# A change to a kernel

A Trainium2 kernel in raw Bass. Each change is traced through the code before it is run; then its result is given, and at the end why.

## The inputs

From the reference program:

~~~python
kernel_name = 'mk_lm_tower_d2_tok_ids1024_r4_1f61da'
~~~

The reference program's inputs, by name, type and shape:

~~~text
x: int32 [8, 256]
L0_tok_head_weight_proj: float32 [256, 256]
L0_tok_head_weight: float32 [256, 5002]
L0_tok_tail_weight_proj_0: float32 [256, 64]
L0_tok_tail_weight_0: float32 [64, 15000]
L0_tok_tail_weight_proj_1: float32 [256, 16]
L0_tok_tail_weight_1: float32 [16, 30000]
L0_attn_Wq: float32 [4, 256, 256]
L0_attn_bq: float32 [4, 256]
L0_attn_Wk: float32 [4, 256, 256]
L0_attn_bk: float32 [4, 256]
L0_attn_Wv: float32 [4, 256, 256]
L0_attn_bv: float32 [4, 256]
L0_attn_Wo: float32 [4, 256, 256]
L0_attn_bo: float32 [4, 256]
L0_attn_ln1_s: float32 [4, 256]
L0_attn_ln1_b: float32 [4, 256]
L0_attn_W1: float32 [4, 256, 1024]
L0_attn_b1: float32 [4, 1024]
L0_attn_W2: float32 [4, 1024, 256]
L0_attn_b2: float32 [4, 256]
L0_attn_ln2_s: float32 [4, 256]
L0_attn_ln2_b: float32 [4, 256]
L0_ffn_Ws1: float32 [256, 128]
L0_ffn_Ws2: float32 [128, 256]
L0_ffn_W1: float32 [8, 256, 128]
L0_ffn_W2: float32 [8, 128, 256]
L0_ffn_Wr: float32 [256, 8]
L1_attn_Wq: float32 [16, 16, 16]
L1_attn_Wp: float32 [256, 256]
L1_attn_bp: float32 [256]
L1_ffn_gate_weight: float32 [64, 256]
L1_ffn_e_bias: float32 [64]
L1_ffn_w1: float32 [64, 128, 256]
L1_ffn_w2: float32 [64, 256, 128]
L1_ffn_w3: float32 [64, 128, 256]
L1_ffn_shared_gate: float32 [256, 256]
L1_ffn_shared_up: float32 [256, 256]
L1_ffn_shared_down: float32 [256, 256]
~~~

## The kernel

This version passes the check below. Parts that the changes do not touch are left out, as marked.

~~~python
import numpy as np
import concourse.bass as bass
from concourse import mybir
from contextlib import ExitStack
F32 = mybir.dt.float32
BF16 = mybir.dt.bfloat16
I32 = mybir.dt.int32
U32 = mybir.dt.uint32
ALU = mybir.AluOpType
ACT = mybir.ActivationFunctionType
AX = mybir.AxisListType
P = 128
# ... lines 13 to 15 left out
NT = T // P
CH = 512
NC = T // CH
# ... lines 19 to 46 left out
def normalise(dve, chain, src, stats, mv, veps, eps, veps_ready, rstd_ready, rstd_count, rstd, dst, carrier):
# ... lines 48 to 55 left out
    dve.tensor_scalar(veps[:, 0:n], mv[:, 0:n, 1], eps, None, ALU.add).then_inc(veps_ready, 1)
    dve.wait_ge(rstd_ready, rstd_count)
    for j in range(n):
        last = dve.tensor_scalar(dst[:, j, :], src[:, j, :], mv[:, j, 0:1], rstd[:, j:j + 1],
                                 ALU.subtract, ALU.mult)
    return last
def embed_phase(nc, ctx0, g, a):
    ctx = ExitStack()
    with nc.cleanup_on_exit(), ctx:
# ... lines 65 to 77 left out
        veps = sb("e_veps", [P, TPC])
        rstd = sb("e_rstd", [P, TPC])
        mhalf = sb("e_mhalf", [P, TPC])
# ... lines 81 to 94 left out
        s_ve = sem("e_veps_ready")
        s_rs = sem("e_rstd_ready")
# ... lines 97 to 113 left out
        def _(pool):
            make_identity(nc, ident, s_id, pool)
            pool.memset(g["ones"][:, :], 1.0)
            pool.memset(mhalf[:, :], -0.5).then_inc(s_mh, 1)
            pool.wait_ge(s_idx, 1)
            pool.wait_ge(s_mh, 1)
            def norm(c):
                pool.wait_ge(s_ve, c + 1)
                pool.tensor_tensor(rstd[:, :], veps[:, :], mhalf[:, :], ALU.pow).then_inc(s_rs, 1)
# ... lines 123 to 136 left out
        def _(dve):
# ... lines 138 to 144 left out
            for c in range(NC):
# ... lines 146 to 149 left out
                normalise(dve, chain, hc, stats, mv, veps, 1e-5, s_ve, s_rs, c + 1, rstd, xn, g["carrier"]).then_inc(s_xn, 1)
        @block.tensor
        def _(pe):
# ... lines 153 to 162 left out
            def xn_transposed(c):
                pe.wait_ge(s_xn, c + 1)
                if c:
                    pe.wait_ge(s_xc, c)
                to_columns(pe, pX, xn, ident).then_inc(s_xt, 1)
            rows_transposed(0)
            for t in range(NT):
# ... lines 170 to 179 left out
                if t % TPC == LATE and t > TPC:
                    xn_transposed(t // TPC - 1)
            xn_transposed(NC - 1)
# ... lines 183 to 203 left out
def normaliser(dve, chain, last_stats, h, stats, mv, veps, eps, veps_ready, rstd_ready, rstd):
# ... lines 205 to 208 left out
    dve.tensor_scalar(veps[:, :], mv[:, :, 1], eps, None, ALU.add).then_inc(veps_ready, 1)
    dve.wait_ge(rstd_ready, 1)
    def rows_scaled(c, dst):
        for j in range(TPC):
            t = c * TPC + j
            last = dve.tensor_scalar(dst[:, j, :], h[:, t, :], mv[:, t, 0:1], rstd[:, t:t + 1], ALU.subtract, ALU.mult)
# ... lines 215 to 230 left out
def blocks_phase(nc, ctx0, g, a):
    ctx = ExitStack()
    with nc.cleanup_on_exit(), ctx:
# ... lines 234 to 270 left out
        veps = sb("b_veps", [P, TPC])
        rstd = sb("b_rstd", [P, TPC])
        mhalf = sb("b_mhalf", [P, TPC])
# ... lines 274 to 294 left out
        s_ve = sem("b_veps_ready")
        s_rs = sem("b_rstd_ready")
# ... lines 297 to 505 left out
        def _(pool):
            pool.memset(mhalf[:, :], -0.5).then_inc(s_mh, 1)
# ... lines 508 to 510 left out
            with pool.Fori(0, ITEMS) as i:
                for j in range(2):
                    pool.wait_ge(s_ve, 2 * i + j + 1)
                    pool.tensor_tensor(rstd[:, :], veps[:, :], mhalf[:, :], ALU.pow).then_inc(s_rs, 1)
# ... lines 515 to 518 left out
        def _(dve):
# ... lines 520 to 522 left out
            def body(s, l):
# ... lines 524 to 533 left out
                if ln1(s):
                    n += 1
                    dve.wait_ge(s_n, 2 * NC * l + n)
                    last = normalise(dve, chain, pN, stats, mv, veps, 1e-6, s_ve, s_rs, 2 * NC * l + n, rstd, xn[0], g["carrier"])
# ... lines 538 to 540 left out
                if ln2(s):
                    n += 1
                    dve.wait_ge(s_n, 2 * NC * l + n)
                    last = normalise(dve, chain, pN, stats, mv, veps, 1e-6, s_ve, s_rs, 2 * NC * l + n, rstd, xn[1], g["carrier"])
# ... lines 545 to 588 left out
def shared0_phase(nc, ctx0, g, a):
    ctx = ExitStack()
    with ctx:
# ... lines 592 to 603 left out
        veps = sb("f_veps", [P, NT])
        rstd = sb("f_rstd", [P, NT])
        mhalf = sb("f_mhalf", [P, NT])
# ... lines 607 to 625 left out
        s_ve = sem("f_veps_ready")
        s_rs = sem("f_rstd_ready")
# ... lines 628 to 641 left out
        s_c = sem("f_count_done")
# ... lines 643 to 649 left out
        def _(pe):
# ... lines 651 to 654 left out
            def xn_transposed(c):
                pe.wait_ge(s_xn, c + 1)
                if c:
                    pe.wait_ge(s_x, c)
                to_columns(pe, pR, xn, ident).then_inc(s_r, 1)
            xn_transposed(0)
            for c in range(NC):
# ... lines 662 to 676 left out
                if c + 1 < NC:
                    xn_transposed(c + 1)
# ... lines 679 to 685 left out
            pe.matmul(pL[:, 0:1], g["ones"][:, :], most[:, :], start=True, stop=True).then_inc(s_c, 1)
        @block.scalar
        def _(act):
            def x_copied(c):
                act.wait_ge(s_r, c + 1)
                for k in range(KD):
                    last = act.activation(XT[:, k, c * CH:(c + 1) * CH], pR[k][:, :], ACT.Copy)
                last.then_inc(s_x, 1)
            x_copied(0)
            for c in range(NC):
# ... lines 696 to 699 left out
                if c + 1 < NC:
                    x_copied(c + 1)
# ... lines 702 to 704 left out
        def _(pool):
            pool.memset(mhalf[:, :], -0.5).then_inc(s_mh, 1)
            pool.wait_ge(s_mh, 1)
            pool.wait_ge(s_ve, 1)
            pool.tensor_tensor(rstd[:, :], veps[:, :], mhalf[:, :], ALU.pow).then_inc(s_rs, 1)
        @block.vector
        def _(dve):
# ... lines 712 to 719 left out
            rows_scaled = normaliser(dve, chain, last, h, stats, mv, veps, 1e-5, s_ve, s_rs, rstd)
# ... lines 721 to 745 left out
            dve.wait_ge(s_c, 1)
# ... lines 747 to 810 left out
            with dve.If(any_routed > 0):
                dve.sem_inc(s_ha, 1)
                with dve.Fori(0, EXPERTS0) as e:
                    dve.tensor_copy(pe_col[:, :], prob[:, :, bass.ds(e, 1)]).then_inc(s_pr, 1)
                    dve.wait_ge(s_pr, e + 1)
                    for c in range(NC):
                        dve.wait_ge(s_re, NC * e + c + 1)
                        dve.tensor_tensor(act2[:, :], relu[:, :], relu[:, :], ALU.mult).then_inc(s_sq, 1)
                        dve.wait_ge(s_d, NC * e + c + 2)
                        for j in range(TPC):
                            t = c * TPC + j
                            last = dve.scalar_tensor_tensor(h[:, t, :], pD[:, j, :], pe_col[:, t:t + 1], h[:, t, :],
                                                            ALU.mult, ALU.add)
                        last.then_inc(s_ha, 1)
                        dve.wait_ge(s_ha, NC * e + c + 2)
                dve.nop()
HEADS = 16
DH = 16
SEQS = T // SEQ
SPLIT = 3
LEFT = (0, 0, 1, 1, 0, 2, 1, 2)
RIGHT = (0, 1, 0, 1, 2, 0, 2, 1)
QUAD = 4
HW = P // QUAD
PACKS = 3
def queries_phase(nc, ctx0, g, a):
    ctx = ExitStack()
    with ctx:
        def sb(name, shape, dt=F32):
            return ctx.enter_context(nc.sbuf_tensor(name, shape, dt))
        def pb(name, shape, dt=F32):
            return ctx.enter_context(nc.psum_tensor(name, shape, dt))
        def sem(name):
            return ctx.enter_context(nc.semaphore(name))
        ident, h, qn = g["ident"], g["h"], g["qn"]
        wq = sb("q_wq", [P, KD, P])
        stats = sb("q_stats", [P, NT, 6])
        mv = sb("q_mv", [P, NT, 2])
        veps = sb("q_veps", [P, NT])
        rstd = sb("q_rstd", [P, NT])
        mhalf = sb("q_mhalf", [P, NT])
        xn = sb("q_xn", [P, 2, TPC, D])
        xT = sb("q_xT", [P, 2, KD, CH])
        part = sb("q_part", [P, 2, SPLIT, KD, CH], BF16)
        rest = sb("q_rest", [P, KD, CH])
        pR = [pb(f"q_pR{i}", [P, CH]) for i in range(KD)]
        pQ = [pb(f"q_pQ{i}", [P, CH]) for i in range(KD)]
        pN = [pb(f"q_pN{i}", [P, 2, D]) for i in range(2)]
        s_z = sem("q_weights_zeroed")
        s_w = sem("q_weights_loaded")
        s_c = sem("q_constants_made")
        s_dve = sem("q_dve_steps")
        s_ve = sem("q_veps_ready")
        s_rs = sem("q_rstd_ready")
        s_xn = sem("q_xn_ready")
        s_r = sem("q_xn_transposed")
        s_x = sem("q_xT_ready")
        s_q = sem("q_projected")
        s_n = sem("q_rows_projected")
        s_p1 = sem("q_part1_ready")
        s_r1 = sem("q_rest_ready")
        s_p2 = sem("q_part2_ready")
        s_p3 = sem("q_part3_ready")
        s_ne = sem("q_rows_ready")
        s_st = [sem(f"q_parts{i}_stored") for i in range(2)]
        block = ctx.enter_context(nc.Block())
        @block.sync
        def _(sp):
            sp.wait_ge(s_z, 1)
            for hd in range(HEADS):
                p0 = hd % 8 * DH
                sp.dma_start(wq[p0:p0 + DH, hd // 8, p0:p0 + DH], a["wq1"][hd]).then_inc(s_w, 16)
            for c in range(NC):
                sp.wait_ge(s_p3, c + 1)
                for i in range(SPLIT):
                    sp.dma_start(g["qparts"][i].rearrange("(k p) t -> p k t", p=P)[:, :, c * CH:(c + 1) * CH],
                                 part[:, c % 2, i, :, :]).then_inc(s_st[c % 2], 16)
            for i in range(2):
                sp.wait_ge(s_st[i], 16 * SPLIT * NC // 2)
        @block.gpsimd
# ... lines 891 to 904 stand in the diff
            pe.wait_ge(s_w, 16 * HEADS)
            def xn_transposed(c):
                pe.wait_ge(s_xn, c + 1)
                if c:
                    pe.wait_ge(s_x, c)
# ... lines 910 to 917 stand in the diff
                for k in range(KD):
                    last = pe.matmul(pQ[k][:, :], wq[:, k, :], xT[:, c % 2, k, :], start=True, stop=True)
                last.then_inc(s_q, 1)
                if c:
                    pe.wait_ge(s_ne, c)
                for j in range(TPC):
                    for k in range(KD):
# ... lines 925 to 930 stand in the diff
                act.wait_ge(s_r, c + 1)
                if c >= 2:
                    act.wait_ge(s_n, c - 1)
                for k in range(KD):
                    last = act.activation(xT[:, c % 2, k, :], pR[k][:, :], ACT.Copy)
# ... lines 936 to 943 stand in the diff
                for k in range(KD):
                    last = act.activation(part[:, c % 2, 0, k, :], pQ[k][:, :], ACT.Copy)
# ... lines 946 to 951 stand in the diff
            dve.tensor_copy(g["ident_b"][:, :], ident[:, :]).then_inc(s_dve, 1)
            chain.n += 1
            for t in range(NT):
                last = dve.bn_stats(stats[:, t, :], h[:, t, :])
            rows_scaled = normaliser(dve, chain, last, h, stats, mv, veps, 1e-5, s_ve, s_rs, rstd)
            rows_scaled(0, xn[:, 0, :, :]).then_inc(s_xn, 1)
            for c in range(NC):
                if c + 1 < NC:
                    if c >= 1:
                        dve.wait_ge(s_r, c)
                    rows_scaled(c + 1, xn[:, (c + 1) % 2, :, :]).then_inc(s_xn, 1)
                dve.wait_ge(s_p1, c + 1)
                if c:
                    dve.wait_ge(s_p3, c)
                for k in range(KD):
                    last = dve.tensor_tensor(rest[:, k, :], pQ[k][:, :], part[:, c % 2, 0, k, :], ALU.subtract)
                last.then_inc(s_r1, 1)
                dve.wait_ge(s_n, c + 1)
                for i in range(2):
                    last = dve.tensor_copy(qn[:, c * TPC + 2 * i:c * TPC + 2 * i + 2, :, :],
                                           pN[i][:, :, :].rearrange("p a (h d) -> p a h d", d=DH))
                last.then_inc(s_ne, 1)
                dve.wait_ge(s_p2, c + 1)
                dve.wait_ge(s_r1, c + 1)
                dve.tensor_tensor(part[:, c % 2, 2, :, :], rest[:, :, :], part[:, c % 2, 1, :, :], ALU.subtract).then_inc(s_p3, 1)
            dve.wait_ge(s_ne, NC)
def attention_phase(nc, ctx0, g, a):
    ctx = ExitStack()
    with ctx:
        def sb(name, shape, dt=F32):
            return ctx.enter_context(nc.sbuf_tensor(name, shape, dt))
        def pb(name, shape, dt=F32):
            return ctx.enter_context(nc.psum_tensor(name, shape, dt))
        def sem(name):
            return ctx.enter_context(nc.semaphore(name))
        ident, h, qn, sel = g["ident"], g["h"], g["qn"], g["sel"]
        NTS = SEQ // P
        QUADS = HEADS // QUAD
        wp = sb("a_wp", [P, KD, D])
        bp = sb("a_bp", [1, D])
        one = sb("a_one", [1, P])
        left = sb("a_left", [P, PACKS, HEADS, SEQ], BF16)
        right = sb("a_right", [P, PACKS, HEADS, SEQ], BF16)
        qs = sb("a_qs", [P, PACKS, NTS, HEADS, HW])
        nmax = sb("a_nmax", [P, NTS, HEADS])
        nrest = sb("a_nrest", [P, NTS, HEADS])
        npart = sb("a_npart", [P, NTS, P], BF16)
        nT = sb("a_nT", [P, PACKS, SEQ], BF16)
        ET = sb("a_ET", [P, 4, NTS, SEQ])
        OT = sb("a_OT", [P, 2, SEQ])
        rrec = sb("a_rrec", [P, QUADS, NTS, QUAD])
        y = sb("a_y", [P, NTS, D])
        yT = sb("a_yT", [P, KD, SEQ])
        pA = [pb(f"a_pA{i}", [P, NTS, SEQ]) for i in range(2)]
        pB = [pb(f"a_pB{i}", [P, NTS, SEQ]) for i in range(2)]
        pO = [pb(f"a_pO{i}", [P, SEQ]) for i in range(2)]
        pR = pb("a_pR", [P, NTS, P])
        pC = pb("a_pC", [P, KD, SEQ])
        pM = pC[:, 0, :].bitcast(BF16)[:, 0:SEQ]
        pH = pC[:, :, :].rearrange("p k t -> p (k t)").rearrange("p (n d) -> p n d", d=D)
        s_w = sem("a_weights_loaded")
        s_one = sem("a_constants_made")
        s_pk = [sem(f"a_packs{i}_loaded") for i in range(PACKS)]
        s_qs = sem("a_qs_ready")
        s_s = sem("a_scores_done")
        s_m = sem("a_max_ready")
        s_nr = sem("a_max_parts_ready")
        s_sp = sem("a_max_rest_ready")
        s_nt = sem("a_max_transposed")
        s_nte = sem("a_maxT_ready")
        s_b = sem("a_shifted_done")
        s_e = sem("a_exp_ready")
        s_o = sem("a_heads_done")
        s_ot = sem("a_quad_copied")
        s_r = sem("a_quad_transposed")
        s_rr = sem("a_sums_inverted")
        s_y = sem("a_y_ready")
        s_yt = sem("a_y_transposed")
        s_yte = sem("a_yT_ready")
        s_p = sem("a_projected")
# ... lines 1032 to 1177 left out
                    if hd in (5, 9, 13):
                        quad_copied(i, l, hd // QUAD - 1)
                    if i and hd == 1:
                        quad_copied(i - 1, l, QUADS - 1)
                    if i and hd == 6:
                        y_copied(i - 1, l)
                if i < SEQS - 1:
                    maxima_copied(i + 1, l)
            maxima_copied(0, 0)
            sequences(act, body)
            quad_copied(SEQS - 1, 0, QUADS - 1)
            y_copied(SEQS - 1, 0)
        @block.vector
        def _(dve):
            def maximum(i, l, hd):
                dve.wait_ge(s_s, HEADS * (PACKS * l + i) + hd + 1)
                dve.tensor_reduce(nmax[:, :, hd], pA[hd % 2][:, :, :], AX.X, ALU.max, negate=True).then_inc(s_m, 1)
            def split(i, l):
                n = PACKS * l + i
                dve.wait_ge(s_m, HEADS * (n + 1))
                if i:
                    dve.wait_ge(s_nt, n)
                dve.tensor_copy(npart[:, :, 0:HEADS], nmax[:, :, :]).then_inc(s_nr, 1)
                dve.wait_ge(s_nr, 3 * n + 1)
                dve.tensor_tensor(nrest[:, :, :], nmax[:, :, :], npart[:, :, 0:HEADS], ALU.subtract).then_inc(s_sp, 1)
                dve.wait_ge(s_sp, n + 1)
                dve.tensor_copy(npart[:, :, HEADS:2 * HEADS], nrest[:, :, :]).then_inc(s_nr, 1)
                dve.wait_ge(s_nr, 3 * n + 2)
                dve.tensor_tensor(npart[:, :, 2 * HEADS:SPLIT * HEADS], nrest[:, :, :], npart[:, :, HEADS:2 * HEADS], ALU.subtract)\
                    .then_inc(s_nr, 1)
            def divide(i, l, k):
                n = QUADS * (PACKS * l + i) + k
                quad = pR[:, :, :].rearrange("p t (g c) -> p t g c", c=HW)
                dve.wait_ge(s_r, n + 3)
                dve.reciprocal(rrec[:, k, :, :], quad[:, :, :, DH]).then_inc(s_rr, 1)
                dve.wait_ge(s_rr, n + 1)
                if k == 0 and i:
                    dve.wait_ge(s_yt, PACKS * l + i)
                dve.tensor_tensor(y[:, :, k * QUAD * DH:(k + 1) * QUAD * DH].rearrange("p t (g d) -> p t g d", d=DH),
                                  quad[:, :, :, 0:DH], rrec[:, k, :, :].unsqueeze(3).to_broadcast([P, NTS, QUAD, DH]), ALU.mult)\
                    .then_inc(s_y, 1)
            def add(i, l):
                n = PACKS * l + i
                dve.wait_ge(s_p, n + 1)
                rows = h[:, NTS * i:NTS * (i + 1), :] if isinstance(l, int) else h[:, bass.ds(NTS * n, NTS), :]
                dve.tensor_tensor(rows, rows, pH[:, :, :], ALU.add).then_inc(s_h, 1)
            def body(i, l):
                for hd in range(HEADS):
                    if i < SEQS - 1 and hd < HEADS - 1:
                        if hd == 0:
                            maximum(i + 1, l, 0)
                        maximum(i + 1, l, hd + 1)
                        if hd == HEADS - 2:
                            split(i + 1, l)
                    if hd in (7, 11, 15):
                        divide(i, l, hd // QUAD - 1)
                    if i and hd == 3:
                        divide(i - 1, l, QUADS - 1)
                    if i and hd == 9:
                        add(i - 1, l)
            dve.wait_ge(s_one, 4)
            dve.sem_inc(s_y, 1)
            for i in range(2):
                dve.sem_inc(s_r, 1)
            for i in range(4):
                dve.sem_inc(s_o, 1)
            for hd in range(HEADS):
                maximum(0, 0, hd)
            split(0, 0)
            sequences(dve, body)
            divide(SEQS - 1, 0, QUADS - 1)
            add(SEQS - 1, 0)
            dve.wait_ge(s_h, SEQS)
NEXP = 64
TOPK = 8
CAP = 256
NG = 8
TG = 4
EPG = NEXP // NG
ROUTE_SCALE = 2.5
# ... lines 1258 to 1264 stand in the diff
def router_phase(nc, ctx0, g, a):
    ctx = ExitStack()
    with ctx:
        def sb(name, shape, dt=F32):
            return ctx.enter_context(nc.sbuf_tensor(name, shape, dt))
        def pb(name, shape, dt=F32):
            return ctx.enter_context(nc.psum_tensor(name, shape, dt))
        def sem(name):
            return ctx.enter_context(nc.semaphore(name))
        ident, h, idx, ones_b, before = (g[n] for n in ("ident", "h", "idx", "ones_b", "before"))
        gate = sb("m_gate", [P, KD, NEXP])
        sgate = sb("m_sgate", [P, KD, KS * P])
        sup = sb("m_sup", [P, KD, KS * P])
        sdown = sb("m_sdown", [P, KS, D])
        ebias = sb("m_ebias", [P, NEXP])
        hc = sb("m_hc", [P, TPC, D])
        stats = sb("m_stats", [P, NT, 6])
        mv = sb("m_mv", [P, NT, 2])
        veps = sb("m_veps", [P, NT])
        rstd = sb("m_rstd", [P, NT])
        mhalf = sb("m_mhalf", [P, NT])
        mvc = sb("m_mvc", [P, TPC, 2])
        rstdc = sb("m_rstdc", [P, TPC])
        xn = sb("m_xn", [P, TPC, D])
        xT = sb("m_xT", [P, KD, CH])
        lower = sb("m_lower", [P, NG, NG])
        first_i = sb("m_first_i", [P, NEXP], I32)
        first = sb("m_first", [P, NEXP])
        tok_i = sb("m_tok_i", [P, NT], I32)
        tok = sb("m_tok", [P, NT])
        zeros = sb("m_zeros", [P, ST])
        score = sb("m_score", [P, TPC, NEXP])
        sfc = sb("m_sfc", [P, TPC, NEXP])
        top2 = sb("m_top2", [P, TPC * NG, 8])
        gs = sb("m_gs", [P, TPC, NG])
        gt = sb("m_gt", [P, TPC, NG * NG])
        eq = sb("m_eq", [P, TPC, NG * NG])
        eql = sb("m_eql", [P, TPC, NG * NG])
        rank = sb("m_rank", [P, TPC * NG])
        keep = sb("m_keep", [P, TPC * NG])
        kept = sb("m_kept", [P, TPC, NEXP])
        cand = sb("m_cand", [P, TPC, NEXP])
        v8 = sb("m_v8", [P, TPC, 8])
        rest = sb("m_rest", [P, TPC, NEXP])
        M = sb("m_M", [P, TPC, NEXP])
        Mb = sb("m_Mb", [P, TPC, NEXP], BF16)
        w = sb("m_w", [P, TPC, NEXP])
        wsum = sb("m_wsum", [P, TPC])
        wsum2 = sb("m_wsum2", [P, TPC])
        wrec = sb("m_wrec", [P, TPC])
        wfull = sb("m_wfull", [P, TPC, NEXP])
        valid = sb("m_valid", [P, TPC, NEXP])
        slot = sb("m_slot", [P, TPC, NEXP])
        slot1 = sb("m_slot1", [P, TPC, NEXP])
        wv = sb("m_wv", [P, TPC, NEXP])
        s8 = sb("m_s8", [P, TPC, TOPK])
        v8b = sb("m_v8b", [P, TPC * TOPK], BF16)
        kall = sb("m_kall", [1, NT + 1])
        kcnt = sb("m_kcnt", [1, TPC])
        some = sb("m_some", [1, TPC, TOPK])
        mch = sb("m_mch", [P, NEXP])
        cum = [sb("m_cum", [P, NEXP]), g["taken"][:, 0:NEXP]]
        sg = sb("m_sg", [P, KS, CH])
        sgg = sb("m_sgg", [P, KS, CH])
        hid = sb("m_hid", [P, KS, CH])
        pR = [pb(f"m_pR{i}", [P, CH]) for i in range(KD)]
        pGF = pb("m_pGF", [P, 2, TPC, NEXP])
        pG = pGF[:, 0, :, :]
        pF = pGF[:, 1, 0, 0:TPC * TOPK]
        pP = pb("m_pP", [P, TPC, NEXP])
        pA = [pb(f"m_pA{i}", [P, CH]) for i in range(2 * KS)]
        s_w = sem("m_weights_loaded")
        s_z = sem("m_zeros_made")
        s_zd = sem("m_list_zeroed")
        s_c = sem("m_constants_made")
        s_cc = sem("m_constants_cast")
        s_dve = sem("m_dve_steps")
        s_ve = sem("m_veps_ready")
        s_rs = sem("m_rstd_ready")
        s_xn = sem("m_xn_ready")
# ... lines 1345 to 1385 left out
        def _(pool):
            pool.memset(zeros[:, :], 0.0).then_inc(s_z, 1)
            pool.memset(mhalf[:, :], -0.5).then_inc(s_c, 1)
            pool.memset(ones_b[:, :], 1.0).then_inc(s_c, 1)
            pool.memset(before[:, :], 1.0).then_inc(s_c, 1)
            pool.memset(lower[:, :, :], 1.0).then_inc(s_c, 1)
            pool.wait_ge(s_c, 4)
            pool.affine_select(out=before[:, :], in_=before[:, :], compare_op=ALU.is_gt, fill=0.0, base=0,
                               pattern=[[1, P]], channel_multiplier=-1).then_inc(s_c, 1)
            pool.affine_select(out=lower[:, :, :], in_=lower[:, :, :], compare_op=ALU.is_gt, fill=0.0, base=0,
                               pattern=[[1, NG], [-1, NG]], channel_multiplier=0).then_inc(s_c, 1)
            pool.iota(first_i[:, :], [[CAP, NEXP]], base=1, channel_multiplier=0).then_inc(s_c, 1)
            pool.iota(tok_i[:, :], [[P, NT]], base=0, channel_multiplier=1).then_inc(s_c, 1)
            pool.wait_ge(s_zd, 16)
            pool.wait_ge(s_cc, 2)
            pool.wait_ge(s_ve, 1)
            pool.tensor_tensor(rstd[:, :], veps[:, :], mhalf[:, :], ALU.pow).then_inc(s_rs, 1)
            for t in range(NT):
# ... lines 1404 to 1406 left out
                def scatter(q):
                    for k in range(q * KSTEP, (q + 1) * KSTEP):
# ... lines 1409 to 1418 left out
            total = pool.value_load(g["kwait"][0:1, NT:NT + 1], min_val=NT * 16 * KSTEP, max_val=NT * 16 * TOPK)
            pool.wait_ge(s_sl, total)
        @block.tensor
        def _(pe):
            pe.wait_ge(s_c, 8)
# ... lines 1424 to 1484 left out
        def _(dve):
            dve.wait_ge(s_c, 8)
# ... lines 1487 to 1501 left out
            dve.tensor_scalar(veps[:, :], mv[:, :, 1], 1e-5, None, ALU.add).then_inc(s_ve, 1)
            dve.wait_ge(s_rs, 1)
            XLINKS, LINKS = 1, 25
            def rows_normalised(l, chain):
                dve.tensor_copy(mvc[:, :, :], mv[:, bass.ds(l * TPC, TPC), :])
                dve.tensor_copy(rstdc[:, :], rstd[:, bass.ds(l * TPC, TPC)])
# ... lines 1508 to 1519 left out
            def body(l, opening, last_chunk):
# ... lines 1521 to 1579 left out
                link(dve.tensor_reduce(kcnt[:, :], some[:, :, :].rearrange("o t (q s) -> o t q s", s=KSTEP)[:, :, :, 0], AX.X, ALU.add))
                link(dve.tensor_scalar(kcnt[:, :], kcnt[:, :], 1.0, None, ALU.max))
                dve.tensor_scalar(kall[:, bass.ds(l * TPC, TPC)], kcnt[:, :], 16.0 * KSTEP, None, ALU.mult)
# ... lines 1583 to 1614 left out
def experts_phase(nc, ctx0, g, a):
    ctx = ExitStack()
    with ctx:
# ... lines 1618 to 1623 left out
        ident, taken, ones_b, before = g["ident"], g["taken"], g["ones_b"], g["before"]
# ... lines 1625 to 1658 left out
        s_c = sem("x_chosen_counted")
# ... lines 1660 to 1725 left out
        def _(pe):
            pe.matmul(pX[0][:, 0:P], taken[:, :], ones_b[:, :], start=True, stop=True).then_inc(s_c, 1)
# ... lines 1728 to 1796 left out
        def _(dve):
# ... lines 1798 to 1803 left out
            dve.wait_ge(s_c, 1)
# ... lines 1805 to 1830 left out
def combine_phase(nc, ctx0, g, a, out):
    ctx = ExitStack()
    with ctx:
# ... lines 1834 to 1849 left out
        def _(pool):
            for t in range(NT):
# ... lines 1852 to 1855 left out
                def gather(q):
                    for k in range(q * KSTEP, (q + 1) * KSTEP):
# ... lines 1858 to 1886 left out
        def _(act):
            for t in range(NT):
                gathered = act.value_load(g["kwait"][0:1, t:t + 1], min_val=16 * KSTEP, max_val=NT // RINGX * 16 * TOPK)
# ... lines 1890 to 1912 left out
    g["before"] = ctx.enter_context(nc.sbuf_tensor("before", [P, P], BF16))
# ... lines 1914 to 1975 left out
~~~

## The check

Each version is built for the chip and then run in the instruction-level simulator with its race detector on. The run must end, and the outputs must be finite and agree with the reference within bounds. A version can fail by a data race, a semaphore race, a deadlock, NaN or inf, wrong values, a read of memory that it has not written, or a refusal by the build. The simulator fills memory that was never written with NaN and refuses most reads of bytes that still belong to an earlier tile. The race detector takes semaphore waits and drains, with what follows from them, as order. Queue order serves between TensorE's matmuls and transposes, except in the row-tile case below; on another engine it does not order a compute instruction's write after an earlier compute instruction's read, whatever the distance. It also counts as data races, when nothing orders them, two engines on one PSUM bank and 32-partition quadrant, reads included; two matmuls from different row tiles of one tiling mode into one bank and quadrant; and two Pool instructions in which different Q7 cores both read or both write the same 16 partitions, the cores being counted from each operand's start partition. A wait on an engine's compute instruction covers its earlier compute instructions. Most reads of SBUF or PSUM bytes last written under another tensor's name are refused, padding included.

## Change 1, to the kernel above

~~~diff
--- before.py
+++ after.py
@@ -891,14 +891,15 @@
         def _(pool):
             pool.memset(wq[:, :, :], 0.0).then_inc(s_z, 1)
             pool.memset(mhalf[:, :], -0.5).then_inc(s_c, 1)
+            pool.wait_ge(s_c, 1)
+            pool.wait_ge(s_ve, 1)
+            pool.tensor_tensor(rstd[:, :], veps[:, :], mhalf[:, :], ALU.pow).then_inc(s_rs, 1)
             sel = g["sel"]
             pool.memset(sel[:, :, :], 0.0).then_inc(s_c, 1)
             for i in range(SPLIT):
                 pool.wait_ge(s_c, 2 + i)
                 pool.affine_select(out=sel[:, :, :], in_=sel[:, :, :], compare_op=ALU.not_equal, fill=1.0,
                                    base=-HEADS * i, pattern=[[-1, HEADS], [0, P]], channel_multiplier=1).then_inc(s_c, 1)
-            pool.wait_ge(s_ve, 1)
-            pool.tensor_tensor(rstd[:, :], veps[:, :], mhalf[:, :], ALU.pow).then_inc(s_rs, 1)
             pool.wait_ge(s_c, 2 + SPLIT)
         @block.tensor
         def _(pe):
@@ -910,8 +911,6 @@
                 to_columns(pe, pR, xn[:, c % 2, :, :], ident).then_inc(s_r, 1)
             xn_transposed(0)
             for c in range(NC):
-                if c + 1 < NC:
-                    xn_transposed(c + 1)
                 pe.wait_ge(s_x, c + 1)
                 if c:
                     pe.wait_ge(s_r1, c)
@@ -925,6 +924,8 @@
                         last = pe.matmul(pN[j // 2][:, j % 2, k * P:(k + 1) * P], xT[:, c % 2, k, j * P:(j + 1) * P], wq[:, k, :],
                                          start=True, stop=True)
                 last.then_inc(s_n, 1)
+                if c + 1 < NC:
+                    xn_transposed(c + 1)
         @block.scalar
         def _(act):
             def x_copied(c):
@@ -936,8 +937,6 @@
                 last.then_inc(s_x, 1)
             x_copied(0)
             for c in range(NC):
-                if c + 1 < NC:
-                    x_copied(c + 1)
                 act.wait_ge(s_q, c + 1)
                 if c >= 2:
                     act.wait_ge(s_st[c % 2], 16 * SPLIT * (c // 2))
@@ -946,6 +945,8 @@
                 last.then_inc(s_p1, 1)
                 act.wait_ge(s_r1, c + 1)
                 act.activation(part[:, c % 2, 1, :, :], rest[:, :, :], ACT.Copy).then_inc(s_p2, 1)
+                if c + 1 < NC:
+                    x_copied(c + 1)
         @block.vector
         def _(dve):
             chain = Chain(dve, s_dve)
@@ -1258,7 +1259,7 @@
 SLOTS = NEXP * CAP
 ST = SLOTS // P
 SPE = CAP // P
-KSTEP = 2
+KSTEP = 1
 KSTEPS = TOPK // KSTEP
 KS = 2
 HID = 128
~~~

### Trace

1. The hunks in order.
- `queries_phase`, Pool: `wait_ge(s_ve, 1)` and the `pow` into `rstd` move before the `sel` memset and selects, behind an added `wait_ge(s_c, 1)`.
- PE: `xn_transposed(c + 1)` moves to the end of trip c (`pR`, `xn`, `s_xn`, `s_x`, `s_r`).
- ACT: `x_copied(c + 1)` moves to the end of trip c (`xT`, `pR`, `s_r`, `s_n`, `s_x`).
- Constants: `KSTEP` goes from 2 to 1 and `KSTEPS` from 4 to 8. It touches `some`, `kcnt`, `kall`, `kwait`, scatter and gather loops.

2. Pool: is `mhalf` ready for `pow`? Its memset is the only `s_c` increment issued before `wait_ge(s_c, 1)`, so value 1 means that memset. The `sel` memset makes 2, and the selects wait at 2, 3, 4 and raise it to 5; the final wait is 2 + 3 = 5. Each value has one producer. The operands are full-partition SBUF, so each Q7 core keeps its own partitions.

3. Could Pool now block on `s_ve` something DVE needs? Before `veps`, DVE copies `ident` to `ident_b`, runs `bn_stats` on `h` and enters `normaliser`; none of the printed lines waits on `s_c` or reads `sel`. SP needs `s_z`, incremented before the new wait. The early `pow` adds no cycle.

4. PE, ACT and DVE, trip 0. PE transposes chunk 0 (`s_r`=1), ACT copies it (`s_x`=1), and PE projects (`s_q`=1, `s_n`=1). PE then waits `s_xn`>=2, which DVE issues at the top of trip 0, and `s_x`>=1, then makes `s_r`=2. ACT, after `s_q`, writes part 0 (`s_p1`=1), waits `s_r1`>=1 from DVE, makes `s_p2`=1, then waits `s_r`>=2. DVE needs `s_p1`, `s_n` and `s_p2`, all at 1. Nothing needs `s_x`=2 before ACT gives it.

5. A middle trip, c=2. PE waits `s_x`>=3, given at the end of ACT trip 1, `s_r1`>=2 and `s_ne`>=2 from DVE trip 1. DVE waits `s_r`>=2, from PE trip 0, then issues `s_xn`=4. ACT waits `s_q`>=3 and 48 on `s_st[0]`; chunk 0's three DMAs supply 48, gated by `s_p3`=1. In the last trip both guards `c + 1 < NC` skip the helpers, and DVE gets `s_p1` and `s_n` for NC. No cycle appears.

6. Is `pR` overwritten while ACT reads it? `xn_transposed(c + 1)` waits `s_x`>=c+1, incremented by ACT's last copy from `pR` of chunk c. The wait travels with the helper. `pR`, `pQ` and `pN` are separate tensors of one 2 KiB bank each, so ACT reading `pQ` beside PE filling `pR` shares no bank.

7. Is `xT` reused early? `x_copied(2)` writes slot 0 and waits `s_n`>=1, after PE's chunk 0 reads. `x_copied(1)` writes fresh slot 1. For `pQ`, PE at c waits `s_r1`>=c, and DVE reached that increment only after `s_p1`>=c, so both readers of chunk c-1 are covered.

8. Are `rest` and `part` still guarded? DVE overwrites `rest` at c after its trip c-1 waited `s_p2`>=c, covering ACT's read, and after `s_p3`>=c. ACT's `part` slot keeps its `s_st` wait. `xn` slot (c+1)%2 waits `s_r`>=c, covering the transpose of chunk c-1. Closed.

9. `KSTEP`=1: does the view stay legal? `some` is `[1, TPC, 8]`; (q s) with s=1 gives q=8, index 0 selects every flag. The reduction gives 0 to 8, the max gives at least 1, and `kall` becomes 16 to 128 per tile. The previous maximum was 4 × 32 = 128 too.

10. Do the bounds fit? The total is at least NT·16 and at most NT·128, matching `min_val=NT * 16 * KSTEP` and the unchanged maximum. Combine's minimum becomes 16, one k step. The loops `range(q * KSTEP, (q + 1) * KSTEP)` cover one k each. 16 and its multiples are exact in fp32.

11. Could an odd k, previously carried with its pair, now be skipped wrongly? The printed lines count flags per k; the conditions in `scatter` and `gather`, how `some` is made and how combine treats skipped rows are left out. Skipping already existed for later pairs, and nothing printed fixes the step at 2.

12. The riskiest new access is the late `pR` refill, closed by `pe.wait_ge(s_x, c)` inside the helper. The residual risk is hidden `KSTEP` code. The forecast is a pass.

Verdict before the run: it passes the check (chance of passing: 84 in 100).

### Result

The version passed the check.

## Why change 1 passed

A near version failed with a data race:

~~~text
RaceCondition: Single-core race (core 0)
READ(q_mhalf) without proper synchronization with prior op WRITE(q_mhalf) which is Pool instruction #115, but this READ is only synchronized with Pool instructions through #113.
Prior Instruction I-4125 :  PL Memset out=[dt.float32@q_mhalf_set:[[16, 128], [1, 16]]] mode=Const constant=3204448256  update:S[q_constants_made]++1
Current Instruction I-4127 :  PL TensorTensor wait:S[q_veps_ready]>=1 out=[dt.float32@q_rstd_set:[[16, 128], [1, 16]]] in=[dt.float32@q_veps_set:[[16, 128], [1, 16]], dt.float32@q_mhalf_set:[[16, 128], [1, 16]]] op=AluOpType.pow  update:S[q_rstd_ready]++1
~~~

From that version to this one:

~~~diff
--- before.py
+++ after.py
@@ -892,4 +892,5 @@
             pool.memset(wq[:, :, :], 0.0).then_inc(s_z, 1)
             pool.memset(mhalf[:, :], -0.5).then_inc(s_c, 1)
+            pool.wait_ge(s_c, 1)
             pool.wait_ge(s_ve, 1)
             pool.tensor_tensor(rstd[:, :], veps[:, :], mhalf[:, :], ALU.pow).then_inc(s_rs, 1)
~~~

The weak point is `mhalf` on Pool. Before the change, the `pow` stood after `pool.wait_ge(s_c, 2 + i)` in the select loop. Those waits at 2, 3 and 4 implied that the first `s_c` increment, the one on the `mhalf` memset, had happened. Moving the `pow` ahead of the `sel` work leaves all of them behind it. The added `pool.wait_ge(s_c, 1)` replaces them. At that point only the `mhalf` memset has incremented `s_c`, so value 1 can mean nothing else.

The near version lacks exactly that line. Its message names the pair: the Memset of `q_mhalf` (I-4125, updating `q_constants_made`) and the TensorTensor (I-4127), which waits only for `q_veps_ready`>=1. That wait orders `veps`, which DVE wrote, but not Pool's own earlier memset: the read is synchronised "only" through #113, while the write is #115. The deciding rule comes from the check and the message: issue order on Pool does not order a read after a write; a semaphore wait does.

The PE and ACT moves hold because the waits travel with the helpers: `pe.wait_ge(s_x, c)` guards `pR`, and `act.wait_ge(s_n, c - 1)` guards `xT`.

With `KSTEP = 1` the counts run from 16 to 128 per tile, inside the printed bounds.

On a chip. No chip run of this version is shown, and a pass in the simulator leaves that open.

The trace in hindsight. The forecast was right. Step 2 decided it: it asked whether `mhalf` is ready and closed the question with `wait_ge(s_c, 1)` and the single producer of value 1. Step 12 ranks the late `pR` refill as the riskiest access, while the near run shows that the `mhalf` read was one missing line from a race. Step 11 rested on left-out lines for the scatter, gather and `some` code; the pass settles that doubt for the tested inputs. Step 3's claim that the early `pow` adds no cycle rested partly on the left-out body of `normaliser`, and the pass settles that too.

To carry over. When a Pool instruction is moved ahead of other work on its queue, list the semaphore waits it used to follow, and check that each operand written earlier by Pool itself still has a wait on its producer or on a later Pool compute instruction, or an explicit drain, since a wait on another engine's semaphore need not cover it.
